# Moving the transposition of the normalised second-stage input from PE and ScalarE to the DMA crossbar, with new semaphore bookkeeping and a reordered ScalarE loop body

A Trainium2 kernel in raw Bass, reviewed for correctness before it was run.

## The reference

~~~python
import numpy as np
import jax
import jax.numpy as jnp
def _softmax(x, axis=-1):
    return jax.nn.softmax(x, axis=axis)
def _gelu(x):
    return jax.nn.gelu(x, approximate=True)
def _silu(x):
    return jax.nn.silu(x)
def _sigmoid(x):
    return jax.nn.sigmoid(x)
def _layernorm(x, axis=-1, eps=1e-05):
    m = jnp.mean(x, axis=axis, keepdims=True)
    v = jnp.var(x, axis=axis, keepdims=True)
    return (x - m) / jnp.sqrt(v + eps)
def _scatter_add(tgt, idx, src, axis=0):
    return tgt.at[idx].add(src)
def _segment_sum(src, seg, n):
    return jax.ops.segment_sum(src, seg, n)
kernel_name = 'mk_xattn_ffn_d1_seqx_r2_37bf70'
def setup_inputs(seed: int=0):
    np.random.seed(seed)
    _w = jnp.asarray
    def _rec_inputs():
        import jax
        import jax.numpy as jnp
        _rk = jax.random.key(seed)
        x = -7.109e-05 + 0.9999 * jax.random.normal(jax.random.fold_in(_rk, 1), (4, 1024, 1024), jnp.float32)
        _lenS = 1024 - jax.random.randint(jax.random.fold_in(_rk, 7), (4,), 0, max(1, 1024 // 4) + 1, jnp.int32)
        _lenS2 = 1024 - jax.random.randint(jax.random.fold_in(_rk, 8), (4,), 0, max(1, 1024 // 4) + 1, jnp.int32)
        _ctx_2048P = jax.random.normal(jax.random.fold_in(_rk, 11), (4, 16, 1024), jnp.float32)
        _ctx_2048c = jax.random.dirichlet(jax.random.fold_in(_rk, 511), 0.3 * jnp.ones((16,), jnp.float32), (4, 1024))
        _ctx_2048t = jnp.einsum('bsk,bkd->bsd', _ctx_2048c, _ctx_2048P)
        _ctx_2048t = _ctx_2048t * jax.lax.rsqrt(jnp.mean(jnp.square(_ctx_2048t)) + 1e-12) * 0.953939
        ctx_2048 = -3.05549e-07 + 0.0199987 * (_ctx_2048t + 0.3 * jax.random.normal(jax.random.fold_in(_rk, 611), (4, 1024, 1024), jnp.float32))
        return (x, ctx_2048)
    x, ctx_2048 = _rec_inputs()
    def _L0_xattn_setup():
        import jax, jax.numpy as jnp
        import numpy as np
        FP8_MAX = 448.0
        ACT_EPS = 0.0001
        W_EPS = 1e-06
        BLK = 128
        def quant_dequant_act_1x128(x):
            E, M, K = x.shape
            xb = x.reshape(E, M, K // BLK, BLK)
            amax = jnp.max(jnp.abs(xb), axis=-1, keepdims=True)
            safe = jnp.maximum(amax, ACT_EPS)
            q = (xb * (FP8_MAX / safe)).astype(jnp.float8_e4m3fn)
            return (q.astype(jnp.float32) * (safe / FP8_MAX)).reshape(E, M, K)
        def quant_dequant_weight_128x128(w):
            E, N, K = w.shape
            wb = w.reshape(E, N // BLK, BLK, K // BLK, BLK)
            amax = jnp.max(jnp.abs(wb), axis=(2, 4), keepdims=True)
            safe = jnp.maximum(amax, W_EPS)
            q = (wb * (FP8_MAX / safe)).astype(jnp.float8_e4m3fn)
            return (q.astype(jnp.float32) * (safe / FP8_MAX)).reshape(E, N, K)
        key = jax.random.key(seed)
        kx, kw = jax.random.split(key)
        E, M, K, N = (8, 2048, 1024, 1024)
        x = jax.random.normal(kx, (E, M, K), dtype=jnp.float32)
        weight = jax.random.normal(kw, (E, N, K), dtype=jnp.float32) * 0.02
        return {'x': x, 'weight': weight}
    _L0_xattn_all = _L0_xattn_setup()
    _L0_xattn_in = {k: v for k, v in _L0_xattn_all.items() if k in ()}
    del _L0_xattn_all
    def _L0_ffn_setup():
        import jax, jax.numpy as jnp
        import numpy as np
        NUM_EXPERTS = 32
        TOP_K = 6
        N_GROUPS = 4
        N_LIMITED_GROUPS = 2
        key = jax.random.key(seed)
        ks = jax.random.split(key, 8)
        H, M = (1024, 704)
        SH = 2 * M
        s = 0.02
        return {'hidden_states': jax.random.normal(ks[0], (4, 1024, H), jnp.float32), 'gate_w': jax.random.normal(ks[1], (H, NUM_EXPERTS), jnp.float32) * s, 'w_gate': jax.random.normal(ks[2], (NUM_EXPERTS, H, M), jnp.float32) * s, 'w_up': jax.random.normal(ks[3], (NUM_EXPERTS, H, M), jnp.float32) * s, 'w_down': jax.random.normal(ks[4], (NUM_EXPERTS, M, H), jnp.float32) * s, 'sw_gate': jax.random.normal(ks[5], (H, SH), jnp.float32) * s, 'sw_up': jax.random.normal(ks[6], (H, SH), jnp.float32) * s, 'sw_down': jax.random.normal(ks[7], (SH, H), jnp.float32) * s}
    _L0_ffn_all = _L0_ffn_setup()
    _L0_ffn_in = {k: v for k, v in _L0_ffn_all.items() if k in ('gate_w', 'w_gate', 'w_up', 'w_down', 'sw_gate', 'sw_up', 'sw_down')}
    del _L0_ffn_all
    return {'x': x, 'ctx_2048': ctx_2048, 'L0_ffn_gate_w': _L0_ffn_in['gate_w'], 'L0_ffn_w_gate': _L0_ffn_in['w_gate'], 'L0_ffn_w_up': _L0_ffn_in['w_up'], 'L0_ffn_w_down': _L0_ffn_in['w_down'], 'L0_ffn_sw_gate': _L0_ffn_in['sw_gate'], 'L0_ffn_sw_up': _L0_ffn_in['sw_up'], 'L0_ffn_sw_down': _L0_ffn_in['sw_down']}
def reference(x, ctx_2048, L0_ffn_gate_w, L0_ffn_w_gate, L0_ffn_w_up, L0_ffn_w_down, L0_ffn_sw_gate, L0_ffn_sw_up, L0_ffn_sw_down):
    import jax
    import jax.numpy as jnp
    def _L0_xattn_ref(x, weight):
        import jax, jax.numpy as jnp
        import numpy as np
        FP8_MAX = 448.0
        ACT_EPS = 0.0001
        W_EPS = 1e-06
        BLK = 128
        def quant_dequant_act_1x128(x):
            E, M, K = x.shape
            xb = x.reshape(E, M, K // BLK, BLK)
            amax = jnp.max(jnp.abs(xb), axis=-1, keepdims=True)
            safe = jnp.maximum(amax, ACT_EPS)
            q = (xb * (FP8_MAX / safe)).astype(jnp.float8_e4m3fn)
            return (q.astype(jnp.float32) * (safe / FP8_MAX)).reshape(E, M, K)
        def quant_dequant_weight_128x128(w):
            E, N, K = w.shape
            wb = w.reshape(E, N // BLK, BLK, K // BLK, BLK)
            amax = jnp.max(jnp.abs(wb), axis=(2, 4), keepdims=True)
            safe = jnp.maximum(amax, W_EPS)
            q = (wb * (FP8_MAX / safe)).astype(jnp.float8_e4m3fn)
            return (q.astype(jnp.float32) * (safe / FP8_MAX)).reshape(E, N, K)
        xq = quant_dequant_act_1x128(x)
        wq = quant_dequant_weight_128x128(weight)
        return jnp.einsum('emk,enk->emn', xq, wq)
    def _L0_ffn_ref(hidden_states, gate_w, w_gate, w_up, w_down, sw_gate, sw_up, sw_down):
        import jax, jax.numpy as jnp
        import numpy as np
        NUM_EXPERTS = 32
        TOP_K = 6
        N_GROUPS = 4
        N_LIMITED_GROUPS = 2
        B, S, H = hidden_states.shape
        E, K = (NUM_EXPERTS, TOP_K)
        x = hidden_states.reshape(-1, H)
        T = x.shape[0]
        scores = jax.nn.sigmoid(x @ gate_w)
        original_scores = scores
        epg = E // N_GROUPS
        sg = scores.reshape(T, N_GROUPS, epg)
        group_scores = jnp.max(sg, axis=-1)
        _, top_groups = jax.lax.top_k(group_scores, N_LIMITED_GROUPS)
        mask = jnp.ones((T, N_GROUPS), dtype=bool)
        mask = mask.at[jnp.arange(T)[:, None], top_groups].set(False)
        sg = jnp.where(mask[:, :, None], -jnp.inf, sg)
        masked_scores = sg.reshape(T, E)
        _, selected_experts = jax.lax.top_k(masked_scores, K)
        weights = jnp.take_along_axis(original_scores, selected_experts, axis=-1)
        weights = weights / jnp.sum(weights, axis=-1, keepdims=True)
        sel_flat = selected_experts.ravel()
        x_exp = jnp.repeat(x, K, axis=0)
        sort_idx = jnp.argsort(sel_flat)
        xs = x_exp[sort_idx]
        group_sizes = jnp.bincount(sel_flat, length=E).astype(jnp.int32)
        g = jax.lax.ragged_dot(xs, w_gate, group_sizes)
        u = jax.lax.ragged_dot(xs, w_up, group_sizes)
        d = jax.lax.ragged_dot(jax.nn.silu(g) * u, w_down, group_sizes)
        unsort_idx = jnp.argsort(sort_idx)
        out = d[unsort_idx].reshape(T, K, H)
        expert_out = jnp.sum(out * weights[..., None], axis=1)
        shared = jax.nn.silu(x @ sw_gate) * (x @ sw_up) @ sw_down
        return (expert_out + shared).reshape(B, S, H)
    x = x + _L0_xattn_ref(_layernorm(x, axis=-1), ctx_2048)
    x = x + _L0_ffn_ref(_layernorm(x, axis=-1), L0_ffn_gate_w, L0_ffn_w_gate, L0_ffn_w_up, L0_ffn_w_down, L0_ffn_sw_gate, L0_ffn_sw_up, L0_ffn_sw_down)
    return x
_drawn_inputs = setup_inputs
def setup_inputs(seed=0):
    import zlib
    import numpy as np
    out = dict(_drawn_inputs(seed))
    spreads = {}
    factors = {}
    for name, (base, spread) in spreads.items():
        noise = np.random.default_rng([zlib.crc32(name.encode()), seed]).standard_normal(out[name].shape)
        drawn = base * np.exp(spread * noise) if base else spread * noise
        out[name] = jnp.asarray(drawn.astype(out[name].dtype))
    for name, factor in factors.items():
        out[name] = (out[name] * factor).astype(out[name].dtype)
    return out
~~~

## The kernel before

This version passed the check below.

Parts that the change does not touch are left out, as marked.

~~~python
import itertools
from contextlib import ExitStack
import concourse.bass as bass
from concourse import mybir
F32 = mybir.dt.float32
F16 = mybir.dt.float16
I32 = mybir.dt.int32
U32 = mybir.dt.uint32
ALU = mybir.AluOpType
ACT = mybir.ActivationFunctionType
AX = mybir.AxisListType
ds = bass.ds
P = 128
B, S, H = 4, 1024, 1024
E, TOPK, GROUPS, TOPG = 32, 6, 4, 2
M = 704
KH = H // P
KM = -(-M // P)
M_LAST = M - (KM - 1) * P
T = B * S
TT = T // P
BT = S // P
CH = M // 2
FULL = T * TOPK // P
EXTRA = E - 1
SLOT_TILES = FULL + EXTRA + 1
GU_CUTS = ((0, 512), (512, 1024), (1024, 2 * M))
IDX_TILES = SLOT_TILES + 4
K_LAST = (KM - 1) * P
assert M_LAST * 2 == P
MS, MA, MB = 256, 512, 640
assert MS + MA + MB == 2 * M
KS, KA, KB = MS // P, MA // P, MB // P
LOW, AT_A, AT_B = MS + E, MS, MS + MA
SCOLS = LOW + MS
CHUNKS_S, CHUNKS_A, CHUNKS_B = KH + KS, KH + KA, KH + KB
ACOLS = CHUNKS_A * H
GU_CUTS_A = ((0, 512), (512, 1024))
GU_CUTS_B = ((0, 512), (512, 1024), (1024, 2 * MB))
GU = KH * 2 * M
WCOLS = GU + KM * H
CHUNKS = KH + KM
STAGES = 4
BUF_UNIT = 64
FP8_MAX, ACT_EPS, W_EPS, LN_EPS = 448.0, 1e-4, 1e-6, 1e-5
EXP_MASK = 0x7F800000
FP8_MIN_EXP = 2.0 ** -6
FP8_ROUND = 1.5 * 2.0 ** 20
WSCALE = 256.0
HSCALE = 16.0
FAR = 2.0 ** 20
NEG = -1.0e30
class Chain:
    def __init__(self, engine, sem, base):
        self.engine, self.sem, self.base, self.n = engine, sem, base, 0
    def __call__(self, instruction):
        mark(self, instruction)
        wait_last(self)
def mark(step, instruction):
    step.n += 1
    instruction.then_inc(step.sem, 1)
def wait_last(step):
    if step.n:
        step.engine.wait_ge(step.sem, step.base + step.n)
def build(nc, x, ctx_in, gate_w, w_gate, w_up, w_down, sw_gate, sw_up, sw_down, out):
    x_rows = x.rearrange("b s d -> (b s) d")
    c_rows = ctx_in.rearrange("b s d -> (b s) d")
    o_rows = out.rearrange("b s d -> (b s) d")
    rows_x = nc.dram_tensor("rows_x", (T, 2 * H), F16).ap()
    cols_x = nc.dram_tensor("cols_x", (T, 2 * H), F16).ap()
    rows_x1 = nc.dram_tensor("rows_x1", (T, H), F32).ap()
    list_rows = nc.dram_tensor("list_rows", (P * SLOT_TILES, 2), I32).ap()
    with ExitStack() as stack:
        def sb(name, shape, dt):
            return stack.enter_context(nc.sbuf_tensor(name, shape, dt))
        def psum(name, shape, dt):
            return stack.enter_context(nc.psum_tensor(name, shape, dt))
        def sem(name):
            return stack.enter_context(nc.semaphore(name))
# ... lines 80 to 138 left out
        n_gu = 2 * ACOLS
        def a_weights(half, c, at, end):
            return at_start[:, half * ACOLS + c * H + at:half * ACOLS + c * H + end]
        def s_gu_weights(half, k, at=0, end=SCOLS):
            return at_start[:, n_gu + (2 * k + half) * SCOLS + at:n_gu + (2 * k + half) * SCOLS + end]
        n_s_down = n_gu + 2 * KH * SCOLS
        assert n_s_down + H <= 2 * WCOLS
        s_down_places = (early[:, n_lg:n_lg + H], early[:, n_lg + H:n_lg + 2 * H],
                         at_start[:, n_s_down:n_s_down + H], s_down[:, :])
        def s_down_weights(half, k, at=0, end=H):
            return s_down_places[2 * k + half][:, at:end]
        sil_s, hid_s = stage[:, 0, H:H + MS], stage[:, 1, H:H + MS]
# ... lines 151 to 197 left out
        qin_in, qin_free, rounded, deq_ready = ([sem(f"{n}_{kind}") for kind in kinds]
            for n in ("qin_in", "qin_free", "rounded", "deq_ready"))
        unrounded_x, ctx_high = sem("unrounded_x"), sem("ctx_high")
        q_high = sem("q_high")
        max_turned, max_step, max_spread = (sem(n) for n in ("max_turned", "max_step", "max_spread"))
        xres_in, block_max, block_max_all, ctr_done, ctr_free = (sem(n) for n in (
            "xres_in", "block_max", "block_max_all", "ctr_done", "ctr_free"))
        var_q_ready, std_q_ready, scale_q_ready, norm_q = (sem(n) for n in (
            "var_q_ready", "std_q_ready", "scale_q_ready", "norm_q"))
        var_l_ready, std_l_ready, scale_l_ready, norm_l = (sem(n) for n in (
            "var_l_ready", "std_l_ready", "scale_l_ready", "norm_l"))
        x1_free, x2_high, x2_ready = (sem(n) for n in ("x1_free", "x2_high", "x2_ready"))
        tr_done, tr_free, attn_done, x1_out, x2_out = (sem(n) for n in (
            "tr_done", "tr_free", "attn_done", "x1_out", "x2_out"))
        ctx_step, mean_step, scale_step, x_step, ln_step = (sem(n) for n in (
            "ctx_step", "mean_step", "scale_step", "x_step", "ln_step"))
        route_step, top_ready, sig_ready, mask_ready, rank_done, rank_used, slots_ready, tables_ready = (
            sem(n) for n in ("route_step", "top_ready", "sig_ready", "mask_ready", "rank_done", "rank_used",
                             "slots_ready", "tables_ready"))
        lists_clear, lists_blank, list_out, lists_in = (sem(n) for n in (
            "lists_clear", "lists_blank", "list_out", "lists_in"))
        xt_out = sem("xt_out")
        xin_in, xt_in, gu_done, silu_done = (sem(n) for n in ("xin_in", "xt_in", "gu_done", "silu_done"))
        hid_done, hid_high, hid_low, ht_in, down_done, d_free, d_out = (sem(n) for n in (
            "hid_done", "hid_high", "hid_low", "ht_in", "down_done", "d_free", "d_out"))
        act_turn, dve_turn, pool_turn = (sem(n) for n in ("act_turn", "dve_turn", "pool_turn"))
        comb_done, o_out = sem("comb_done"), sem("o_out")
        up_done, x_index, y_index, y_in, y_sum, y_out = (sem(n) for n in (
            "up_done", "x_index", "y_index", "y_in", "y_sum", "y_out"))
        stage_in = [sem(f"stage_in{i}") for i in range(STAGES)]
        side_in = [sem(f"side_in{u}") for u in range(2)]
        CONSTS = 10
        X, CTX = 0, 1
        LEAD = 3
        CLEAD = BT + 2
        X_SETS = 2 * TT
        N_R = 2 * TT
        N_ALL = N_R + FULL
        N_MAX = N_R + SLOT_TILES
        LIST_FROM = 9
        LISTS_A_TILE = 2
        B_FROM = 14
        assert TT % 2 == 0 and N_ALL % 2 == 0 and N_MAX % 2 == 0
        CTX_STEPS, MEAN_STEPS, X_STEPS, LN_STEPS = 5, 2, 6, 3
        X_TO_Q = 4
        RANK_AT = 6
        def scale_of_ctx(c, k):
            return from_c[:, ds(c, 1), k:k + 1].rearrange("p a k -> p (a k)")
        SLICE, HALF_A, HALF_B, FIRST, SECOND, EVEN, ODD = range(7)
        chunks_before = tuple(itertools.accumulate((0, CHUNKS_S, CHUNKS_A, CHUNKS_B, CHUNKS, CHUNKS, CHUNKS)))
        PAIR = 2 * CHUNKS
        assert PAIR % STAGES == 0
        def piece(o, c):
            return chunks_before[o] + c
        def cast_of(o, c):
            return c + 1 if o == HALF_B else CHUNKS_B + piece(o, c) - chunks_before[SECOND] + 1
        def split_step(o, c):
            return 2 * (piece(o, c) if o < HALF_B else CHUNKS_S + CHUNKS_A + c)
        def stage_of(o, c):
            return piece(o, c) % STAGES
        def landed(o, c):
            return sum(48 if g < KH else 32 for g in range(piece(o, c) + 1) if g % STAGES == stage_of(o, c))
        PAIR_LANDED = 32 * PAIR // STAGES
        def set_of_x(i):
            return i if isinstance(i, int) and i < 2 else i * 2 - 2
        def set_of_x2(i):
            return X_SETS - TT + i if isinstance(i, int) and i >= TT - 2 else i * 2 + 3
        block = stack.enter_context(nc.Block())
        @block.sync
        def _(sp):
            def load_gu(o, c, m, gate, up):
                st = stage_of(o, c)
                sp.dma_start(stage[:, st, 0:m], gate[c * P:(c + 1) * P, :]).then_inc(stage_in[st], 16)
                sp.dma_start(stage[:, st, m:2 * m], up[c * P:(c + 1) * P, :]).then_inc(stage_in[st], 16)
            def load_down(o, c, r0, down):
                st = stage_of(o, c)
                for h in range(2):
                    sp.dma_start(stage[:, st, h * 512:(h + 1) * 512],
                                 down[r0:r0 + P, h * 512:(h + 1) * 512]).then_inc(stage_in[st], 16)
            def load_piece(o, c, gate, up, down):
                if c < KH:
                    load_gu(o, c, M, gate, up)
                elif c < CHUNKS - 1:
                    load_down(o, c, (c - KH) * P, down)
                else:
                    st = stage_of(o, c)
                    for h in range(2):
                        sp.dma_start(stage[h * M_LAST:(h + 1) * M_LAST, st, 0:H],
                                     down[K_LAST:M, :]).then_inc(stage_in[st], 16)
            def load_slice(c):
                if c < KH:
# ... lines 289 to 295 left out
            def load_half(o, c, at, m):
                if c < KH:
                    load_gu(o, c, m, sw_gate[:, at:at + m], sw_up[:, at:at + m])
                else:
                    load_down(o, c, at + (c - KH) * P, sw_down)
            def load_a(c):
# ... lines 302 to 304 left out
                sp.wait_ge(qin_free[kind], i + 1)
                sp.dma_start(qin[kind], (x_rows, c_rows)[kind][ds(i * P, P), :]).then_inc(qin_in[kind], 16)
            def load_res(i):
                sp.wait_ge(x1_free, i + 1)
                sp.dma_start(xres, x_rows[ds(i * P, P), :]).then_inc(xres_in, 16)
            def store_x1(i):
                sp.wait_ge(x1_free, i + 2)
                sp.dma_start(rows_x1[ds(i * P, P), :], x1b).then_inc(x1_out, 16)
            def store_x2(i):
                sp.wait_ge(x2_ready, i + 2)
                sp.dma_start(rows_x[ds(i * P, P), :], x2nat.rearrange("p a d -> p (a d)")).then_inc(x2_out, 16)
            def store_xt(i):
                sp.wait_ge(tr_free, set_of_x2(i) + 2)
                sp.dma_start(cols_x[ds(i * P, P), :], xT_pair[:, 0, :, :].rearrange("p k n -> p (k n)")).then_inc(xt_out, 16)
            load_q(CTX, 0)
            load_q(X, 0)
            load_res(0)
            for c in range(STAGES):
                load_slice(c)
            for c in range(1, BT + 1):
                load_q(CTX, c)
                if 2 <= c < CHUNKS_S - STAGES + 2:
                    sp.wait_ge(conv_done, c - 1)
                    load_slice(c + (STAGES - 2))
            load_q(X, 1)
# ... lines 330 to 332 left out
            load_q(CTX, CLEAD)
            def around(i, x=True, ctx=True, cols=True):
                store_x1(i)
                if not isinstance(i, int) or i < TT - 1:
# ... lines 337 to 402 left out
        def _(pool):
# ... lines 404 to 417 left out
            g.iota(iota_e[:, :], pattern=[[1, E]], base=0, channel_multiplier=0,
                   allow_small_or_imprecise_dtypes=True).then_inc(const_ready, 1)
            g.iota(token[:, :], pattern=[[P, TT]], base=0, channel_multiplier=1,
                   allow_small_or_imprecise_dtypes=True).then_inc(const_ready, 1)
            g.iota(iota_t[:, :], pattern=[[1, SLOT_TILES]], base=0, channel_multiplier=0,
                   allow_small_or_imprecise_dtypes=True).then_inc(const_ready, 1)
            g.memset(lists[:, :, :], int(FAR)).then_inc(lists_clear, 1)
            g.memset(amax[:, :, :], 0.0).then_inc(const_ready, 1)
            for kind in (X, CTX):
                pool.sem_inc(deq_ready[kind], 1)
            pool.sem_inc(x2_ready, 1)
            def split(o, c, cols, high, low):
                st = stage_of(o, c)
                raw = stage[:, st, 0:cols]
                step = split_step(o, c)
                pool.wait_ge(stage_in[st], landed(o, c))
                pool.sem_inc(pool_turn, 1)
                g.tensor_scalar(high, raw, WSCALE, 1.0, ALU.mult, ALU.mult).then_inc(conv_step, 1)
                g.tensor_scalar(raw, raw, WSCALE, 1.0, ALU.mult, ALU.mult).then_inc(conv_step, 1)
                pool.wait_ge(conv_step, step + 2)
                g.tensor_tensor(low, raw, high, ALU.subtract).then_inc(conv_done, 1)
            def split_piece(o, c, buf):
                cols, at = (2 * M, c * 2 * M) if c < KH else (H, GU + (c - KH) * H)
# ... lines 441 to 453 left out
            def dequantise_x(i):
# ... lines 455 to 457 left out
                if not isinstance(i, int) or i > 0:
                    pool.wait_ge(tr_done, set_of_x(i - 1) + 1)
                g.tensor_tensor(deq[X].rearrange("p (k n) -> p k n", k=KH),
                                quant[X].rearrange("p (k n) -> p k n", k=KH),
# ... lines 462 to 468 left out
            def low_of_x2(i):
                pool.wait_ge(x2_high, i + 1)
                g.tensor_tensor(x2nat[:, 1, :], x2f, x2nat[:, 0, :], ALU.subtract).then_inc(x2_ready, 1)
            def beside(i, ctx=True, x2=True):
                dequantise_x(i + (LEAD - 1))
                if ctx:
# ... lines 475 to 601 left out
        def _(pe):
            def transposes(src, to=ps_t):
                for a in range(2):
                    for k in range(KH):
                        last = nc.tensor.transpose(to[:, a, k * P:(k + 1) * P], src[:, a, k * P:(k + 1) * P],
                                                   ident[:, :])
                return last
            def three(dst, high, low, w_high, w_low, first, last):
                n = len(dst)
                for a, (left, right) in enumerate(((high, w_high), (high, w_low), (low, w_high))):
                    for c in range(n):
                        ins = nc.tensor.matmul(dst[c], left, right[c], start=(first and a == 0),
                                               stop=(last and a == 2))
                return ins
            pe.wait_ge(const_ready, CONSTS)
            pe.sem_inc(ctr_done, 1)
            def tr(src, t, ready, n):
                pe.wait_ge(ready, n)
                pe.wait_ge(tr_free, t + 1)
                transposes(src).then_inc(tr_done, 1)
            def tr_ctx(c):
                pe.wait_ge(deq_ready[CTX], c + 2)
                pe.wait_ge(ctr_free, c + 1)
                for k in range(KH):
                    last = nc.tensor.transpose(ps_t_ctx[:, k, :], q_ctx[:, k * P:(k + 1) * P], ident[:, :])
                last.then_inc(ctr_done, 1)
            def turn_max(c):
                pe.wait_ge(block_max, c + 1)
                nc.tensor.transpose(ps_max[:, 0, :], max_rows[:, :], ident_f[:, :]).then_inc(max_turned, 1)
            def spread_max(c):
                pe.wait_ge(max_spread, c + 1)
                nc.tensor.transpose(ps_max[:, 1, :], max_all[:, :], ident_f[:, :]).then_inc(block_max_all, 1)
            def tr_q(i):
                pe.wait_ge(deq_ready[X], i + 2)
                pe.wait_ge(tr_free, set_of_x(i) + 1)
                for k in range(KH):
                    last = nc.tensor.transpose(ps_t_x[:, k, :], deq[X][:, k * P:(k + 1) * P], ident_f[:, :])
                last.then_inc(tr_done, 1)
            def tr_x2(i):
                tr(x2nat, set_of_x2(i), x2_ready, i + 2)
            def slice_gate_up(i):
                pe.wait_ge(tr_free, set_of_x2(i) + 2)
                pe.wait_ge(s_free, i + 1)
                for k in range(KH):
                    ins = three([ps_gu[:, 0, 0:LOW], ps_gu[:, 1, 0:MS]], xT[:, 0, k, :], xT[:, 1, k, :],
                                [s_gu_weights(0, k, 0, LOW), s_gu_weights(0, k, LOW, SCOLS)],
                                [s_gu_weights(1, k, 0, LOW), s_gu_weights(1, k, LOW, SCOLS)], k == 0, k == KH - 1)
                ins.then_inc(s_gu, 1)
            def slice_down(i):
                pe.wait_ge(s_ht, i * 16 + 16)
                for k in range(KS):
                    ins = three([ps_gu[:, c, :] for c in range(2)], hT_s[:, k, :], hT_s[:, KS + k, :],
                                [s_down_weights(0, k, c * 512, (c + 1) * 512) for c in range(2)],
                                [s_down_weights(1, k, c * 512, (c + 1) * 512) for c in range(2)], k == 0, k == KS - 1)
                ins.then_inc(s_dn, 1)
            def attend(i, b, x2_too=True, down_too=True):
                pe.wait_ge(tr_free, set_of_x(i) + 2)
                pe.wait_ge(ctr_free, (b + 1) * BT + 1)
                pe.wait_ge(x1_free, i + 1)
                for k in range(KH):
                    if x2_too and k == 3:
                        tr_x2(i - 2)
                    if down_too and k == 7:
                        slice_down(i - 3)
                    ins = three([ps_d[:, c, :] for c in range(2)], xqT[:, 0, k, :], xqT[:, 1, k, :],
                                [cT[b % 2][:, 0, k, c * 512:(c + 1) * 512] for c in range(2)],
                                [cT[b % 2][:, 1, k, c * 512:(c + 1) * 512] for c in range(2)], k == 0, k == KH - 1)
                ins.then_inc(attn_done, 1)
            turn_max(0)
            spread_max(0)
            with pe.Fori(0, BT - 1) as c:
                turn_max(c + 1)
                spread_max(c + 1)
                tr_ctx(c)
            tr_ctx(BT - 1)
            turn_max(BT)
            spread_max(BT)
            tr_q(0)
            def step(i, b, x2=True, down=True, ctx=True, ctx_max=True):
                attend(i, b, x2_too=x2, down_too=down)
                if isinstance(i, int) and i == 0:
                    turn_max(BT + 1)
                    spread_max(BT + 1)
                if ctx_max:
                    turn_max(i + CLEAD)
                tr_q(i + 1)
                if ctx:
                    tr_ctx(i + BT)
                if x2:
                    slice_gate_up(i - 2)
                if ctx_max:
                    spread_max(i + CLEAD)
            step(0, 0, x2=False, down=False)
            step(1, 0, x2=False, down=False)
            pe.wait_ge(s_ready, 1)
            step(2, 0, down=False)
            with pe.Fori(3, BT) as i:
                step(i, 0)
# ... lines 700 to 718 left out
                                [a_weights(1, KH + k, c * 512, (c + 1) * 512) for c in range(2)], k == 0, k == KA - 1)
                ins.then_inc(down_done, 1)
            def take_in(n, xt, first=False):
                pe.wait_ge(xt_in, n * 16 + 16)
                if not first:
                    pe.wait_ge(hid_done, n)
                gate_up_a(n, xt)
            def put_down(n, u):
                pe.wait_ge(ht_in, n * 16 + 16)
                pe.wait_ge(d_free, n + 1)
                down_a(n, u)
            slice_gate_up(TT - 3)
            tr_x2(TT - 2)
            pe.wait_ge(weights_ready, 1)
            pe.wait_ge(ctr_free, TT + 1)
            take_in(0, x_tiles[0], first=True)
            slice_down(TT - 3)
            slice_gate_up(TT - 2)
            tr_x2(TT - 1)
            take_in(1, x_second)
            slice_down(TT - 2)
            slice_gate_up(TT - 1)
            pe.wait_ge(x1_free, TT + 1)
            put_down(0, 0)
            slice_down(TT - 1)
            def tile_a(n, u):
                take_in(n, x_tiles[u])
                put_down(n - 1, 1 - u)
            with pe.Fori(1, RANK_AT // 2) as q:
                for u in range(2):
                    tile_a(q * 2 + u, u)
            pe.wait_ge(mask_ready, 1)
            pe.wait_ge(s_free, TT + 1)
            half = TT // 2
            for c in range(2):
                nc.tensor.matmul(ps_rank[:, c, :], upper[:, :],
                                 mask[:, c * half:(c + 1) * half, :].rearrange("p t e -> p (t e)"),
                                 start=True, stop=False)
                nc.tensor.matmul(ps_rank[:, c, :], ones[:, :],
# ... lines 758 to 760 left out
            nc.tensor.matmul(ps_gu[:, 0, 0:E], ones[:, :], pre_b[:, TT - 1, :], start=False,
                             stop=True).then_inc(rank_done, 1)
            with pe.Fori(RANK_AT // 2, TT // 2) as q:
                for u in range(2):
                    tile_a(q * 2 + u, u)
            pe.wait_ge(rank_used, 1)
            def gate_up(n, buf, u):
# ... lines 768 to 772 left out
                ins.then_inc(gu_done, 1)
            def down(n, buf, u):
                outs = [ps_d[:, c, :] for c in range(2)]
                def weights(half, k):
                    at = GU + k * H
                    return [wts[:, buf, half, at + c * 512:at + (c + 1) * 512] for c in range(2)]
# ... lines 779 to 832 left out
            def tile(n, u, start=None):
                ready, buf, buf_before = entry_of(n)
                pe.wait_ge(weights_ready, ready)
                pe.wait_ge(xt_in, n * 16 + 16)
                if start == 0:
# ... lines 838 to 865 left out
            pe.wait_ge(ht_in, n_tiles * 16)
            pe.wait_ge(d_free, r_last + (TT + 1))
            by_buffer(down, n_tiles - 1, buf_before, 1)
        @block.scalar
        def _(act):
            a = nc.scalar
            act.sem_inc(tr_free, 1)
            act.sem_inc(norm_l, 1)
            act.sem_inc(d_free, 1)
            act.sem_inc(s_free, 1)
            act.sem_inc(x1_out, 16)
            act.sem_inc(x2_out, 16)
            def take(high, low, ps):
                for half, to in enumerate((high, low)):
                    last = a.activation(to, ps[:, half, :].rearrange("p (k n) -> p k n", k=KH), ACT.Copy)
                return last
            def take_ctx(c, j, b):
                act.wait_ge(ctr_done, c + 2)
                act.sem_inc(act_turn, 1)
                for k in range(KH):
                    last = a.activation(cT[b % 2][:, 0, k, ds(j * P, P)], ps_t_ctx[:, k, :], ACT.Copy, scale=scale_of_ctx(c, k))
                last.then_inc(ctx_high, 1)
            def take_q(i):
                act.wait_ge(tr_done, set_of_x(i) + 1)
                a.activation(xqT[:, 0], ps_t_x, ACT.Copy).then_inc(q_high, 1)
            def take_x2(i):
                act.wait_ge(tr_done, set_of_x2(i) + 1)
                if not isinstance(i, int) or i > 0:
                    act.wait_ge(xt_out, i * 16)
                    act.sem_inc(act_turn, 1)
                take(xT[:, 0], xT[:, 1], ps_t).then_inc(tr_free, 1)
            def root_q(i):
                act.wait_ge(var_q_ready, i + 1)
                a.activation(std_q[:, :], var_q[:, :], ACT.Sqrt).then_inc(std_q_ready, 1)
            def normalise_q(i):
                act.wait_ge(scale_q_ready, i + 1)
                a.activation(qin[X], qin[X], ACT.Identity, scale=scale_q[:, :], bias=shift_q[:, :]).then_inc(norm_q, 1)
            def scale_of_x(i):
                act.wait_ge(x_step, i * X_STEPS + X_TO_Q)
                act.sem_inc(act_turn, 1)
                for k in range(KH):
                    last = a.activation(quant[X][:, k * P:(k + 1) * P], qin[X][:, k * P:(k + 1) * P], ACT.Copy,
                                        scale=to_q[:, X, k:k + 1])
                last.then_inc(qin_free[X], 1)
            def root_l(i):
                act.wait_ge(var_l_ready, i + 1)
                a.activation(std_l[:, :], var_l[:, :], ACT.Sqrt).then_inc(std_l_ready, 1)
            def normalise_l(i):
                act.wait_ge(scale_l_ready, i + 1)
                act.wait_ge(x2_ready, i + 1)
                a.activation(x2f, x1b, ACT.Identity, scale=scale_l[:, :], bias=shift_l[:, :]).then_inc(norm_l, 1)
            def high_of_x2(i):
                act.wait_ge(norm_l, i + 2)
                act.wait_ge(x2_out, i * 16 + 16)
                a.activation(x2nat[:, 0, :], x2f, ACT.Copy).then_inc(x2_high, 1)
            def slice_silu(i):
                act.wait_ge(s_gu, i + 1)
                a.activation(sil_s, ps_gu[:, 0, 0:MS], ACT.Silu, scale=1.0 / WSCALE).then_inc(s_silu, 1)
                a.activation(lg_all[:, ds(i, 1), :].rearrange("p a e -> p (a e)"), ps_gu[:, 0, MS:LOW],
                             ACT.Copy).then_inc(s_lg, 1)
            def slice_high(i):
                act.wait_ge(s_hid, i + 1)
                if not isinstance(i, int) or i > 0:
                    act.wait_ge(s_ht, i * 16)
                    act.sem_inc(act_turn, 1)
                a.activation(hl_s[:, 0:MS], hid_s, ACT.Copy).then_inc(s_high, 1)
            def slice_turn(i):
                act.wait_ge(s_high, i + 1)
                act.wait_ge(s_low, i + 1)
                if not isinstance(i, int) or i > 0:
                    act.wait_ge(s_dn, i)
                act.sem_inc(act_turn, 1)
                act.dma_start_transpose(hT_s, hl_s).then_inc(s_ht, 16)
            def slice_take(i):
                act.wait_ge(s_dn, i + 1)
                if not isinstance(i, int) or i > 0:
                    act.wait_ge(s_added, i * 16)
                    act.sem_inc(act_turn, 1)
                a.activation(s_out[:, :], ps_gu_flat[:, 0:H], ACT.Copy, scale=1.0 / (WSCALE * HSCALE)).then_inc(s_free, 1)
            def beside(i, j, b, x2_before=True, take_c=True, take_x=True, norm=True, sliced=True, taken=True):
                if take_x:
                    take_q(i + 1)
                if take_c:
                    take_ctx(i + BT, j, b)
                root_l(i)
                if norm:
                    root_q(i + LEAD)
                    normalise_q(i + LEAD)
                if sliced:
                    slice_silu(i - 2)
                normalise_l(i)
                if sliced:
                    slice_high(i - 2)
                    slice_turn(i - 2)
                if norm:
                    scale_of_x(i + LEAD)
                if x2_before:
                    take_x2(i - 1)
                high_of_x2(i)
                if sliced and taken:
                    slice_take(i - 2)
            with act.Fori(0, BT - 1) as c:
                take_ctx(c, c, 0)
            root_q(0)
            normalise_q(0)
            scale_of_x(0)
            take_ctx(BT - 1, BT - 1, 0)
            root_q(1)
            normalise_q(1)
            scale_of_x(1)
# ... lines 976 to 978 left out
            scale_of_x(2)
            beside(0, 0, 1, x2_before=False, sliced=False)
            beside(1, 1, 1, sliced=False)
            for b in range(B - 2):
# ... lines 983 to 989 left out
            beside(TT - 2, None, None, take_c=False, norm=False)
            def load_t(n, i, to):
                if not isinstance(n, int) or n > 0:
                    act.wait_ge(xt_in, n * 16)
                act.dma_start(to.rearrange("p k n -> p (k n)"), cols_x[ds(i * P, P), :]).then_inc(xt_in, 16)
            act.wait_ge(xt_out, 32)
            load_t(0, 0, x_tiles[0])
            act.wait_ge(attn_done, TT)
            load_t(1, 1, x_second)
            beside(TT - 1, None, None, take_c=False, norm=False, take_x=False, taken=False)
            def turn_x(n, u):
                act.wait_ge(xin_in, n * 16 - (N_R - 1) * 16)
                act.sem_inc(act_turn, 1)
                act.dma_start_transpose(x_tiles[u],
                                        xin[:, :, :].rearrange("p a d -> p (a d)")).then_inc(xt_in, 16)
            def silu(n, m=M, ps=ps_gu_flat):
                a.activation(sil_flat[:, 0:m], ps[:, 0:m], ACT.Silu, scale=1.0 / WSCALE).then_inc(silu_done, 1)
            def high_of_hidden(n, first=False, m=M):
                act.wait_ge(hid_done, n + 1)
                if not first:
                    act.wait_ge(ht_in, n * 16)
                a.activation(hid_hl[:, 0:m], hid_flat[:, 0:m], ACT.Copy).then_inc(hid_high, 1)
            def turn_h(n, to, m, freed):
                act.wait_ge(hid_high, n + 1)
                act.wait_ge(hid_low, n + 1)
                if freed is not None:
                    act.wait_ge(down_done, freed)
                act.sem_inc(act_turn, 1)
                act.dma_start_transpose(to, hid_hl[:, 0:2 * m]).then_inc(ht_in, 16)
            def evict(n):
                act.wait_ge(down_done, n + 1)
                if not isinstance(n, int) or n > 0:
                    act.wait_ge(d_out, n * 16)
                a.activation(dout[:, :], ps_d_flat, ACT.Copy, scale=1.0 / (WSCALE * HSCALE)).then_inc(d_free, 1)
            def evict_weighted(n, r, first=False):
                act.wait_ge(down_done, n + 1)
# ... lines 1026 to 1035 left out
            def tile_b(n, u, freed, next_cols=None, turn=False):
# ... lines 1037 to 1042 left out
                if turn:
                    turn_x(n + 2, u)
            def tile(n, u, store=True, first=False):
                act.wait_ge(gu_done, n + 1)
                silu(n)
# ... lines 1048 to 1053 left out
            def slice_last(i):
                slice_silu(i)
                slice_high(i)
                slice_turn(i)
            def tile_a(n, u, next_cols, freed=None, store=True):
                act.wait_ge(gu_done, n + 1)
                silu(n, MA, ps_gu_flat[:, H:2 * H])
                high_of_hidden(n, isinstance(n, int) and n == 0, MA)
                turn_h(n, hT_a[u], MA, freed)
                if next_cols is not None:
                    load_t(n + 2, next_cols, x_tiles[u])
                if store:
                    evict(n - 1)
            tile_a(0, 0, 2, store=False)
            slice_take(TT - 3)
            slice_last(TT - 2)
            take_x2(TT - 1)
            tile_a(1, 1, None, store=False)
            slice_take(TT - 2)
            slice_last(TT - 1)
            act.wait_ge(xt_out, 16 * TT)
            act.wait_ge(s_gu, TT)
            load_t(3, 3, x_tiles[1])
            evict(0)
            slice_take(TT - 1)
            def pairs_a(q):
                for u in range(2):
                    tile_a(q * 2 + u, u, q * 2 + (u + 2), freed=q * 2 + (u - 1))
            with act.Fori(1, RANK_AT // 2) as q:
# ... lines 1083 to 1115 left out
        def _(dve):
# ... lines 1117 to 1136 left out
            def ctx_low(c, j, b):
                dve.wait_ge(ctx_high, c + 1)
                dve.sem_inc(dve_turn, 1)
                for k in range(KH):
                    last = v.scalar_tensor_tensor(out=cT[b % 2][:, 1, k, ds(j * P, P)], in0=ps_t_ctx[:, k, :],
                                                  scalar=scale_of_ctx(c, k), in1=cT[b % 2][:, 0, k, ds(j * P, P)],
                                                  op0=ALU.mult, op1=ALU.subtract)
                last.then_inc(ctr_free, 1)
            def low_of_q(i):
                dve.wait_ge(q_high, i + 1)
                v.tensor_tensor(xqT[:, 1], ps_t_x, xqT[:, 0], ALU.subtract).then_inc(tr_free, 1)
            def quantise(i=None, c=None, choice=iter(())):
                tiles = []
# ... lines 1150 to 1193 left out
                for _ in choice:
                    pass
            def moments(step, src, stats, mv, var, ready):
                v.bn_stats(stats[:, 0:6], src[:, 0:512])
                step(v.bn_stats(stats[:, 6:12], src[:, 512:1024]))
                dve.sem_inc(dve_turn, 1)
                step(v.bn_aggr(mv, stats[:, :]))
                v.tensor_scalar(var, mv[:, 1:2], LN_EPS, None, ALU.add).then_inc(ready, 1)
            def x_moments(i):
                dve.wait_ge(qin_in[X], i * 16 + 16)
# ... lines 1204 to 1233 left out
            def between(i):
# ... lines 1235 to 1237 left out
                yield
            def beside(i, x=True, ctx=True, low=None, sliced=True):
                if ctx:
                    ctx_max(i + CLEAD)
# ... lines 1242 to 1307 left out
            def split_piece(o, c, buf, pair=0, m=M):
# ... lines 1309 to 1312 left out
                dve.wait_ge(stage_in[st], pair * PAIR_LANDED + landed(o, c))
                v.tensor_scalar(high, raw, WSCALE, 1.0, ALU.mult, ALU.mult).then_inc(cast_done, 1)
                dve.wait_ge(cast_done, pair * PAIR + cast_of(o, c))
                v.scalar_tensor_tensor(out=low, in0=raw, scalar=WSCALE, in1=high, op0=ALU.mult,
# ... lines 1317 to 1482 left out
_INS = ["x", "ctx_2048", "L0_ffn_gate_w", "L0_ffn_w_gate", "L0_ffn_w_up", "L0_ffn_w_down", "L0_ffn_sw_gate",
        "L0_ffn_sw_up", "L0_ffn_sw_down"]
def kernel(**inputs):
# ... lines 1486 to 1490 left out
    for name in _INS:
        a = _np.ascontiguousarray(inputs[name])
        arrays[f"in_{name}"] = a
        args.append(nc.dram_tensor(f"in_{name}", a.shape, mybir.dt.from_np(a.dtype), kind="ExternalInput").ap())
    out = nc.dram_tensor("out_0", (B, S, H), F32, kind="ExternalOutput").ap()
# ... lines 1496 to 1499 left out
~~~

## The change

The fp16 high and low halves of the normalised `x1` used to be transposed by PE into PSUM and copied out by ScalarE. The change lets one `dma_start_transpose` on ScalarE's queue write `xT_pair[:, 0]` directly from `x2nat`, which relieves PE, ScalarE and the `ps_t` banks. A new semaphore, `x2t_in`, announces each finished transpose. The counts of `tr_done` and `tr_free` shrink to one per tile of the attention input, and `normalise_l` moves later in ScalarE's loop body.

~~~diff
--- before.py
+++ after.py
@@ -215,9 +215,9 @@
             sem(n) for n in ("route_step", "top_ready", "sig_ready", "mask_ready", "rank_done", "rank_used",
                              "slots_ready", "tables_ready"))
         lists_clear, lists_blank, list_out, lists_in = (sem(n) for n in (
             "lists_clear", "lists_blank", "list_out", "lists_in"))
-        xt_out = sem("xt_out")
+        xt_out, x2t_in = sem("xt_out"), sem("x2t_in")
         xin_in, xt_in, gu_done, silu_done = (sem(n) for n in ("xin_in", "xt_in", "gu_done", "silu_done"))
         hid_done, hid_high, hid_low, ht_in, down_done, d_free, d_out = (sem(n) for n in (
             "hid_done", "hid_high", "hid_low", "ht_in", "down_done", "d_free", "d_out"))
         act_turn, dve_turn, pool_turn = (sem(n) for n in ("act_turn", "dve_turn", "pool_turn"))
@@ -229,9 +229,8 @@
         CONSTS = 10
         X, CTX = 0, 1
         LEAD = 3
         CLEAD = BT + 2
-        X_SETS = 2 * TT
         N_R = 2 * TT
         N_ALL = N_R + FULL
         N_MAX = N_R + SLOT_TILES
         LIST_FROM = 9
@@ -258,11 +257,9 @@
         def landed(o, c):
             return sum(48 if g < KH else 32 for g in range(piece(o, c) + 1) if g % STAGES == stage_of(o, c))
         PAIR_LANDED = 32 * PAIR // STAGES
         def set_of_x(i):
-            return i if isinstance(i, int) and i < 2 else i * 2 - 2
-        def set_of_x2(i):
-            return X_SETS - TT + i if isinstance(i, int) and i >= TT - 2 else i * 2 + 3
+            return i
         block = stack.enter_context(nc.Block())
         @block.sync
         def _(sp):
             def load_gu(o, c, m, gate, up):
@@ -313,9 +310,9 @@
             def store_x2(i):
                 sp.wait_ge(x2_ready, i + 2)
                 sp.dma_start(rows_x[ds(i * P, P), :], x2nat.rearrange("p a d -> p (a d)")).then_inc(x2_out, 16)
             def store_xt(i):
-                sp.wait_ge(tr_free, set_of_x2(i) + 2)
+                sp.wait_ge(x2t_in, i * 16 + 16)
                 sp.dma_start(cols_x[ds(i * P, P), :], xT_pair[:, 0, :, :].rearrange("p k n -> p (k n)")).then_inc(xt_out, 16)
             load_q(CTX, 0)
             load_q(X, 0)
             load_res(0)
@@ -614,12 +611,8 @@
                                                stop=(last and a == 2))
                 return ins
             pe.wait_ge(const_ready, CONSTS)
             pe.sem_inc(ctr_done, 1)
-            def tr(src, t, ready, n):
-                pe.wait_ge(ready, n)
-                pe.wait_ge(tr_free, t + 1)
-                transposes(src).then_inc(tr_done, 1)
             def tr_ctx(c):
                 pe.wait_ge(deq_ready[CTX], c + 2)
                 pe.wait_ge(ctr_free, c + 1)
                 for k in range(KH):
@@ -636,12 +629,10 @@
                 pe.wait_ge(tr_free, set_of_x(i) + 1)
                 for k in range(KH):
                     last = nc.tensor.transpose(ps_t_x[:, k, :], deq[X][:, k * P:(k + 1) * P], ident_f[:, :])
                 last.then_inc(tr_done, 1)
-            def tr_x2(i):
-                tr(x2nat, set_of_x2(i), x2_ready, i + 2)
             def slice_gate_up(i):
-                pe.wait_ge(tr_free, set_of_x2(i) + 2)
+                pe.wait_ge(x2t_in, i * 16 + 16)
                 pe.wait_ge(s_free, i + 1)
                 for k in range(KH):
                     ins = three([ps_gu[:, 0, 0:LOW], ps_gu[:, 1, 0:MS]], xT[:, 0, k, :], xT[:, 1, k, :],
                                 [s_gu_weights(0, k, 0, LOW), s_gu_weights(0, k, LOW, SCOLS)],
@@ -653,15 +644,13 @@
                     ins = three([ps_gu[:, c, :] for c in range(2)], hT_s[:, k, :], hT_s[:, KS + k, :],
                                 [s_down_weights(0, k, c * 512, (c + 1) * 512) for c in range(2)],
                                 [s_down_weights(1, k, c * 512, (c + 1) * 512) for c in range(2)], k == 0, k == KS - 1)
                 ins.then_inc(s_dn, 1)
-            def attend(i, b, x2_too=True, down_too=True):
+            def attend(i, b, down_too=True):
                 pe.wait_ge(tr_free, set_of_x(i) + 2)
                 pe.wait_ge(ctr_free, (b + 1) * BT + 1)
                 pe.wait_ge(x1_free, i + 1)
                 for k in range(KH):
-                    if x2_too and k == 3:
-                        tr_x2(i - 2)
                     if down_too and k == 7:
                         slice_down(i - 3)
                     ins = three([ps_d[:, c, :] for c in range(2)], xqT[:, 0, k, :], xqT[:, 1, k, :],
                                 [cT[b % 2][:, 0, k, c * 512:(c + 1) * 512] for c in range(2)],
@@ -677,9 +666,9 @@
             turn_max(BT)
             spread_max(BT)
             tr_q(0)
             def step(i, b, x2=True, down=True, ctx=True, ctx_max=True):
-                attend(i, b, x2_too=x2, down_too=down)
+                attend(i, b, down_too=down)
                 if isinstance(i, int) and i == 0:
                     turn_max(BT + 1)
                     spread_max(BT + 1)
                 if ctx_max:
@@ -727,15 +716,13 @@
                 pe.wait_ge(ht_in, n * 16 + 16)
                 pe.wait_ge(d_free, n + 1)
                 down_a(n, u)
             slice_gate_up(TT - 3)
-            tr_x2(TT - 2)
             pe.wait_ge(weights_ready, 1)
             pe.wait_ge(ctr_free, TT + 1)
             take_in(0, x_tiles[0], first=True)
             slice_down(TT - 3)
             slice_gate_up(TT - 2)
-            tr_x2(TT - 1)
             take_in(1, x_second)
             slice_down(TT - 2)
             slice_gate_up(TT - 1)
             pe.wait_ge(x1_free, TT + 1)
@@ -874,12 +861,8 @@
             act.sem_inc(d_free, 1)
             act.sem_inc(s_free, 1)
             act.sem_inc(x1_out, 16)
             act.sem_inc(x2_out, 16)
-            def take(high, low, ps):
-                for half, to in enumerate((high, low)):
-                    last = a.activation(to, ps[:, half, :].rearrange("p (k n) -> p k n", k=KH), ACT.Copy)
-                return last
             def take_ctx(c, j, b):
                 act.wait_ge(ctr_done, c + 2)
                 act.sem_inc(act_turn, 1)
                 for k in range(KH):
@@ -887,14 +870,15 @@
                 last.then_inc(ctx_high, 1)
             def take_q(i):
                 act.wait_ge(tr_done, set_of_x(i) + 1)
                 a.activation(xqT[:, 0], ps_t_x, ACT.Copy).then_inc(q_high, 1)
-            def take_x2(i):
-                act.wait_ge(tr_done, set_of_x2(i) + 1)
+            def turn_x2(i):
+                act.wait_ge(x2_ready, i + 2)
                 if not isinstance(i, int) or i > 0:
+                    act.wait_ge(s_gu, i)
                     act.wait_ge(xt_out, i * 16)
-                    act.sem_inc(act_turn, 1)
-                take(xT[:, 0], xT[:, 1], ps_t).then_inc(tr_free, 1)
+                act.sem_inc(act_turn, 1)
+                act.dma_start_transpose(xT_pair[:, 0, :, :], x2nat.rearrange("p a d -> p (a d)")).then_inc(x2t_in, 16)
             def root_q(i):
                 act.wait_ge(var_q_ready, i + 1)
                 a.activation(std_q[:, :], var_q[:, :], ACT.Sqrt).then_inc(std_q_ready, 1)
             def normalise_q(i):
@@ -916,8 +900,11 @@
                 a.activation(x2f, x1b, ACT.Identity, scale=scale_l[:, :], bias=shift_l[:, :]).then_inc(norm_l, 1)
             def high_of_x2(i):
                 act.wait_ge(norm_l, i + 2)
                 act.wait_ge(x2_out, i * 16 + 16)
+                if not isinstance(i, int) or i > 0:
+                    act.wait_ge(x2t_in, i * 16)
+                    act.sem_inc(act_turn, 1)
                 a.activation(x2nat[:, 0, :], x2f, ACT.Copy).then_inc(x2_high, 1)
             def slice_silu(i):
                 act.wait_ge(s_gu, i + 1)
                 a.activation(sil_s, ps_gu[:, 0, 0:MS], ACT.Silu, scale=1.0 / WSCALE).then_inc(s_silu, 1)
@@ -952,16 +939,16 @@
                     root_q(i + LEAD)
                     normalise_q(i + LEAD)
                 if sliced:
                     slice_silu(i - 2)
-                normalise_l(i)
+                if x2_before:
+                    turn_x2(i - 1)
                 if sliced:
                     slice_high(i - 2)
                     slice_turn(i - 2)
                 if norm:
                     scale_of_x(i + LEAD)
-                if x2_before:
-                    take_x2(i - 1)
+                normalise_l(i)
                 high_of_x2(i)
                 if sliced and taken:
                     slice_take(i - 2)
             with act.Fori(0, BT - 1) as c:
@@ -1066,9 +1053,9 @@
                     evict(n - 1)
             tile_a(0, 0, 2, store=False)
             slice_take(TT - 3)
             slice_last(TT - 2)
-            take_x2(TT - 1)
+            turn_x2(TT - 1)
             tile_a(1, 1, None, store=False)
             slice_take(TT - 2)
             slice_last(TT - 1)
             act.wait_ge(xt_out, 16 * TT)
~~~

## The check

The check is the build for the chip, then a run in the instruction-level simulator with its race detector on. The run must end, and the outputs must be finite and agree with the reference within bounds. The ways it can end:

A. it passes
B. a data race: two accesses to the same memory (SBUF, PSUM or DRAM) that nothing orders, a PSUM bank conflict among them
C. a semaphore race: a wait that different increments can meet, or an increment or clear that is not ordered with a wait and can change what the wait sees
D. deadlock or hang: instructions wait on each other for ever, whether the build finds the cycle, the simulator stops, or the run times out
E. NaN or inf turns up in an output or on the way
F. wrong values: finite, but they differ from the reference by more than the check allows
G. a read of memory that was never written or still holds another tile's data, or an access out of bounds
H. the build refuses the kernel: no space, an operand or instruction that the hardware rules do not allow, or a check of the builder such as low-precision accumulation
I. the chip stops the program with an error

## The review, before the run

**`tr_done` and `tr_free`.** Only `tr_q` now raises `tr_done`, and only `low_of_q` raises `tr_free`, above the initial 1.
- With `set_of_x(i) = i`, `tr_q(i)` waits for `tr_free >= i+1`, which `low_of_q(i-1)` supplies.
- `attend(i)` waits for `i+2`, which `low_of_q(i)` supplies. `take_q(i)` waits for `tr_done >= i+1`.
- Pool's `dequantise_x(i)` waits for `tr_done >= i`. All of these match, and `ps_t_x` is still protected.

**`x2nat`.** ScalarE writes the high half and Pool the low half. The store and the new transpose read both.
- `turn_x2(i)` waits for `x2_ready >= i+2`, which is Pool's low half of tile i and, through `x2_high`, ScalarE's high half.
- `high_of_x2(i)` waits for `x2_out >= i*16+16`. With the initial 16, that means stores 0..i-1 are done.
- It also waits for `x2t_in >= i*16`, meaning transposes 0..i-1 are done. Pool's next low write follows through `x2_high`.

**`xT_pair[:, 0]`.** `turn_x2(i)` writes it. `slice_gate_up(i)` and `store_xt(i)` read it after `x2t_in >= i*16+16`.
- The next write waits for `s_gu >= i` and `xt_out >= i*16`, so both readers of tile i-1 are finished.
- The tail keeps `act.wait_ge(xt_out, 16 * TT)` and `act.wait_ge(s_gu, TT)` before `load_t(3, 3, x_tiles[1])`.
- Tile 0 is written earlier than before, since its write no longer trails PE's `s_ready` wait. That matters only if the buffer shares bytes with prologue data, and nothing shown suggests so.

**DMA counts.** Transpose i+1 waits for store i, which waits for transpose i. So `x2t_in` and `xt_out` each have one DMA in flight, and no wait is met by a mixture of partial increments.

**Crossbar.** The Trainium skill's DMA page says transposes in flight on different descriptor streams corrupt each other. Every transpose shown is issued by ScalarE, so there is one stream.

**Layout and numerics.** The source is `[128, 2048]` fp16 and the destination `[128, 16, 128]`, the form `turn_x` already uses. Block `a*KH+k` becomes `xT[:, a, k, :]`, matching PE's old result. The move is bit exact.

**Order of waits on ScalarE, trip i.**
- `turn_x2(i-1)` needs `x2_ready >= i+1`. The old `normalise_l(i)` made that same wait at that place, so nothing new is asked of Pool.
- It needs `s_gu >= i-1`, which `slice_silu(i-2)` has just awaited. At trip 1, `turn_x2(0)` skips this wait and the `xt_out` wait.
- `normalise_l(i)` now follows `slice_high`, `slice_turn` and `scale_of_x`. Those need `s_hid`, `s_low` and `x_step` for the current trip. The expected consumer of `norm_l(i)` on VectorE is the next overwrite of `x1b`, one trip later.
- `slice_gate_up(i-2)` on PE needs `turn_x2(i-2)` and `slice_take(i-3)`, both in the previous ScalarE trip. No cycle.

**Tail.**
- `turn_x2(TT-2)` runs in `beside(TT-1)` and feeds `slice_gate_up(TT-2)`.
- `turn_x2(TT-1)` follows `slice_last(TT-2)`, whose `slice_silu` has seen `s_gu` reach TT-1.
- PE's `take_in(1, x_second)` does not need it. `slice_gate_up(TT-1)` then waits for `TT*16`.
- `load_t(2, 2, ...)` reads a row whose store ScalarE has already awaited.

**Least trusted place.** `act.wait_ge(xt_out, i * 16)` in `turn_x2` now stands before `scale_of_x(i + LEAD)` and `normalise_l`.
- If SP issued `store_xt(i-2)` in `around(i)`, behind a load waiting for that trip's `qin_free[X]`, ScalarE and SP would block each other.
- If `around(i)` stores column tile i-1, the needed store belongs to the previous SP trip and every predecessor is complete.
- The body of `around` is omitted. The second reading fits the `cols` flag and the old ScalarE order, where the take of tile i-1 sits beside the high half of tile i.

**Build.** One more semaphore stays inside the 256 on the core, of which some are reserved. The helpers removed have no remaining use in the visible code.

A 77%, B 5%, C 2%, D 10%, E 1%, F 2%, G 1%, H 2%, I 0%.

Forecast: A

## The result

The version passed the check. It also gave the right result on a Trainium2 chip.

## Why

The version passed the check, and a Trainium2 chip gave the right result. The orderings below explain this from the printed lines. Every counterfactual is not run.

**Counts of `tr_done` and `tr_free`.** The transposes of `x2nat` no longer raise either semaphore, so both now count tiles of the attention input alone.
- `tr_q(i)` waits for `tr_free >= i+1`. The initial 1 plus `low_of_q(0)` to `low_of_q(i-1)` gives exactly that.
- `attend(i)` waits for `i+2`, which `low_of_q(i)` supplies.
- If the old `set_of_x` had stayed, `set_of_x(3)` would be 4 and `tr_q(3)`, in `step(2, ...)`, would wait for `tr_free >= 5`. Only 1 + 3 = 4 would be there.
- The fifth increment is `low_of_q(3)`. It needs `take_q(3)`, which needs `tr_q(3)`, so the kernel would hang (not run).

**`x2nat` under the crossbar read.** The transpose is a DMA, so its place in ScalarE's program does not show that it has finished reading.
- `act.wait_ge(x2t_in, i * 16)` in `high_of_x2` holds the next write of the high half until transposes 0 to i-1 have landed.
- `x2_out` covers only the row store, and no other printed wait between `turn_x2(i-1)` and `high_of_x2(i)` covers the transpose.
- Without that line, no printed wait would keep the `ACT.Copy` into `x2nat[:, 0, :]` from racing with the transpose (not run).
- Pool's low half is ordered through `x2_high`.

**`xT_pair[:, 0]`.** While it holds these tiles, its printed readers are `slice_gate_up(i)` and `store_xt(i)`.
- Both wait for `x2t_in >= i*16+16`. With `i*16` they could read before tile i had landed (not run).
- The next write waits for `xt_out >= i*16`, so the stores of tiles 0 to i-1 have finished.
- It also waits for `s_gu >= i`. In the printed order that wait is redundant: `slice_silu(i-2)` stands before `turn_x2(i-1)` in `beside` and has waited for the same value. In the tail, `slice_last(TT-2)` does the same for `turn_x2(TT-1)`.
- A wait for `s_gu >= i+1` would hang, because `slice_gate_up(i)` itself needs that transpose (not run).

**Partial DMA increments.** `turn_x2(i+1)` waits for `store_xt(i)`, and `store_xt(i)` waits for transpose i. Each semaphore therefore has one DMA in flight, and a count cannot be filled by a later transfer.

**The moved `normalise_l`.** Its wait for `scale_l_ready`, its read of `x1b`, its write of `x2f` and the rise of `norm_l` come later relative to the slice work and `scale_of_x`.
- `high_of_x2` already stood after those steps, so `x2_high` keeps its place.
- `turn_x2(i-1)` waits for `x2_ready >= i+1`, the value the old `normalise_l(i)` awaited at that same place.

**Values.** The fp16 halves are moved without arithmetic. The destination has the block form that `turn_x` and `load_t` already use.

**Not settled.** Most of the body of `around` on SP and VectorE's use of `norm_l` are among the lines left out. The pass shows that neither closes a cycle in this run, but not by which line. The same holds for any other use of the bytes of `xT_pair[:, 0]` before tile 0.

## On a chip

The Trainium skill's DMA page says that crossbar transposes in flight on different descriptor streams can silently corrupt each other. All printed DMA transposes are issued by ScalarE, hence on one stream, and the chip run gave the right result. That the simulator does not model this corruption is shown by nothing here.

## The review in hindsight

The forecast was right. The deciding step followed both buffers through the new DMA: "It also waits for `x2t_in >= i*16`, meaning transposes 0..i-1 are done" for `x2nat`, and the `s_gu` and `xt_out` waits for `xT_pair[:, 0]`. Recounting `tr_done` and `tr_free` with one increment per tile closed the hang that stale counts would have caused. Noting that one DMA is in flight per semaphore closed the partial-count doubt.

The least trusted place was well chosen. `act.wait_ge(xt_out, i * 16)` did move ahead of `scale_of_x`, and the order of SP's stores in `around` could have made that a cycle. The review stated both readings and gave the hang 10%. The pass excludes the blocking one.

One step was thin. The bullet on the move of `normalise_l` rested partly on the "expected consumer" of `norm_l`, an assumption about lines left out. It would have been stronger to add that `high_of_x2` keeps its place after `slice_turn` and `scale_of_x`, so `x2_high` keeps its place although `norm_l` rises later.

## What to carry to other kernels

When work moves from a compute engine to a DMA, give both sides of the buffer a wait on the DMA's completion: readers of the destination and the next writer of the source. Check also that the DMA itself waits for the writers of its source and for the earlier readers of its destination. When one kind of producer stops raising a shared semaphore, recount every remaining wait from the initial value, with numbers for the first few tiles. When a wait moves earlier in an engine's loop body, list what now stands behind it and check that its supplier does not need any of that, directly or through other engines.
